# A change to a kernel

A Trainium2 kernel in raw Bass. Each change is traced through the code before it is run; then its result is given, and at the end why.

## The inputs

From the reference program:

~~~python
kernel_name = 'mk_xattn_seq_d4_seqx_r8_01e98c'
~~~

The reference program's inputs, by name, type and shape:

~~~text
x: float32 [16, 128, 256]
ctx_1024: float32 [16, 128, 128]
pos_1xS: int32 [1, 128]
mask_BxS_ik0: int32 [16, 128]
mask_BxS2_bk0: bool [16, 128]
L0_xattn_W_mem: float32 [256, 128]
L0_xattn_W_gate: float32 [256, 512]
L0_xattn_b_gate: float32 [256]
L0_xattn_norm_w: float32 [256]
L1_xattn_ln_in_w: float32 [256]
L1_xattn_ln_post_attn_w: float32 [256]
L1_xattn_ln_post_cross_w: float32 [256]
L1_xattn_v_qkv: float32 [256, 768]
L1_xattn_l_qkv: float32 [256, 768]
L1_xattn_v_dense: float32 [256, 256]
L1_xattn_l_dense: float32 [256, 256]
L1_xattn_cq_w: float32 [256, 128]
L1_xattn_ckv_w: float32 [128, 256]
L1_xattn_cdense_w: float32 [128, 256]
L1_xattn_v_gate: float32 [256, 688]
L1_xattn_v_up: float32 [256, 688]
L1_xattn_v_down: float32 [688, 256]
L1_xattn_l_gate: float32 [256, 688]
L1_xattn_l_up: float32 [256, 688]
L1_xattn_l_down: float32 [688, 256]
L2_xattn_ln_q_g: float32 [256]
L2_xattn_ln_q_b: float32 [256]
L2_xattn_Wq: float32 [256, 1024]
L2_xattn_Wkv: float32 [128, 2048]
L2_xattn_Wo: float32 [1024, 256]
L2_xattn_attn_gate: float32 [1]
L2_xattn_ln_ff_g: float32 [256]
L2_xattn_ln_ff_b: float32 [256]
L2_xattn_W1: float32 [256, 1024]
L2_xattn_W2: float32 [1024, 256]
L2_xattn_ff_gate: float32 [1]
L3_xattn_ln_q_g: float32 [256]
L3_xattn_ln_q_b: float32 [256]
L3_xattn_Wq: float32 [256, 1024]
L3_xattn_Wkv: float32 [128, 2048]
L3_xattn_Wo: float32 [1024, 256]
L3_xattn_attn_gate: float32 [1]
L3_xattn_ln_ff_g: float32 [256]
L3_xattn_ln_ff_b: float32 [256]
L3_xattn_W1: float32 [256, 1024]
L3_xattn_W2: float32 [1024, 256]
L3_xattn_ff_gate: float32 [1]
~~~

## The kernel

This version passes the check below. Parts that the changes do not touch are left out, as marked.

~~~python
from contextlib import ExitStack
import numpy as np
import concourse.bass as bass
from concourse import mybir
F32 = mybir.dt.float32
BF16 = mybir.dt.bfloat16
I32 = mybir.dt.int32
U8 = mybir.dt.uint8
ALU = mybir.AluOpType
ACT = mybir.ActivationFunctionType
AX_X = mybir.AxisListType.X
P = 128
B = 16
D = 256
DC = D // P
ROWS = 2
UNITS = 2
ITERS = B // (ROWS * UNITS)
TOK = ROWS * P
BANKS = 8
BANK = 512
HEADS = 16
QUAD = 4
GROUPS = HEADS // QUAD
HD1 = D // HEADS
HDC = P // HEADS
HD2 = 64
INNER = HEADS * HD2
IC = INNER // P
EXPERTS = 2
FF1 = 688
F1C = -(-FF1 // P)
FF2 = 1024
F2C = FF2 // P
ROPE_BASE = 10000.0
# ... lines 36 to 42 stand in the diff
    table, at = {}, 0
    for name, chunks, width in parts:
# ... lines 45 to 50 left out
W1B, W1B_COLS = layout([("gate0", DC, F1C * P), ("up0", DC, F1C * P), ("gate1", DC, F1C * P),
                        ("up1", DC, F1C * P), ("down0", F1C, D), ("down1", F1C, D)])
W2A, W2A_COLS = layout([("q", DC, INNER), ("kv", 1, 2 * INNER), ("o", IC, D)])
W2B, W2B_COLS = layout([("w1", DC, FF2), ("w2", F2C, D)])
WA_COLS = max(W1A_COLS, W2A_COLS)
# ... lines 56 to 110 stand in the diff
    "out0": "tanh gated fused stats aggr square mean eps rstd",
    "norm_self": "stats aggr square mean eps pow rstd xn", "norm_mlp": "stats aggr square mean eps pow rstd xn",
# ... lines 113 to 164 stand in the diff
            return ctx.enter_context(nc.sbuf_tensor(name, shape, dt))
        sems = {}
        for kind, events in EVENTS.items():
            for e in events:
                sems[kind, e] = ctx.enter_context(nc.semaphore(f"{kind}_{e}"))
        def sem(name):
            return ctx.enter_context(nc.semaphore(name))
        consts_in = sem("consts_in")
        weights_att = sem("weights_att")
        weights_ff = sem("weights_ff")
        x_in = [sem(f"x_in{u}") for u in range(UNITS)]
        xT_in = [sem(f"xT_in{u}") for u in range(UNITS)]
        ctx_in = [sem(f"ctx_in{u}") for u in range(UNITS)]
# ... lines 178 to 181 left out
        zeroed = sem("zeroed")
        primed = sem("primed")
# ... lines 184 to 186 left out
        w_att = sb("w_att", [P, WA_COLS])
        w_ff = sb("w_ff", [P, WF_COLS])
# ... lines 189 to 191 left out
        hT = [sb(f"hT{u}", [P, EXPERTS * F1C * TOK]) for u in range(UNITS)]
        kbd = [sb(f"kbd{u}", [P, IC * ROWS * 2 * P]) for u in range(UNITS)]
# ... lines 194 to 201 stand in the diff
        stats = sb("stats", [P, UNITS, ROWS, 6])
        aggr = sb("aggr", [P, UNITS, ROWS, 2])
# ... lines 204 to 212 left out
        head_rows = sb("head_rows", [P, 8 + HEADS])
# ... lines 214 to 221 left out
        media = p_ring[2][0:1, :].bitcast(U8)
# ... lines 223 to 228 left out
        ps = [ctx.enter_context(nc.psum_tensor(f"bank{k}", [P, BANK], F32)) for k in range(BANKS)]
# ... lines 230 to 240 left out
        def v_view(kind, u):
            w = head_width(kind) + 1
            at = ROWS * HEADS * (HD1 + 1) if kind == "cross" else 0
            return v[u][:, at:at + ROWS * HEADS * w].rearrange("p (b h w) -> p b h w", b=ROWS, h=HEADS)
        class View:
            pass
        views = []
        for u in range(UNITS):
# ... lines 249 to 253 left out
            w.coT = h[:, 1792:2048]
            w.qT2 = h[:, 0:IC * TOK].rearrange("p (m t) -> p m t", m=IC)
# ... lines 256 to 261 stand in the diff
            w.mix = o[u][:, 512:1024].rearrange("p (b d) -> p b d", b=ROWS)
            w.z = o[u][:, 1024:1536].rearrange("p (b d) -> p b d", b=ROWS)
            w.fused = o[u][:, 1536:2048].rearrange("p (b d) -> p b d", b=ROWS)
# ... lines 265 to 271 stand in the diff
            at = {"self": b * D, "cross": 512 + b * P, "media": b * INNER}[kind] + (1024 if kind != "media" else 0)
            return o[u][:, at + g * QUAD * w:at + (g + 1) * QUAD * w].rearrange("p (h w) -> p h w", w=w)
        def rows(it, u):
            return bass.ds(it * (UNITS * ROWS) + u * ROWS, ROWS)
# ... lines 276 to 293 stand in the diff
        FF_LOADS = {0: 1, 2: 2, 4: 3, 6: 4}
        CTX_BEFORE = {0: 0, 1: ITERS, 3: 2 * ITERS, 5: 3 * ITERS}
        block = ctx.enter_context(nc.Block())
        @block.sync
        def _(sp):
            for dst, src in ((rope_tab, "rope_tab"), (token, "token"), (pos_i, "pos"), (tt, "tt"), (media, "media"),
                             (gates, "gates"), (ident, "ident"), (causal, "causal"), (head_rows, "head_rows"),
                             (vec, "vec"), (rows0, "rows0")):
                sp.dma_start(dst[:, :] if len(dst.shape) == 2 else dst[:, :, :], dram[src]).then_inc(consts_in, 16)
            sp.dma_start(w_ff[:, 0:W0_COLS], dram["w0"]).then_inc(weights_ff, 16)
            sp.dma_start(w_att[:, 0:W1A_COLS], dram["w1a"]).then_inc(weights_att, 16)
            for (kind, event), n in PRIME.items():
                if n:
                    sp.sem_inc(sems[kind, event], n)
            sp.sem_inc(primed, 1)
            def load_ctx(ph, it, u, reader):
# ... lines 310 to 340 stand in the diff
        @block.tensor
        def _(pe):
            def mm(dst, lhsT, rhs, first, last):
                return pe.matmul(dst, lhsT, rhs, start=first, stop=last)
            def done(ins, s):
                ins.then_inc(sems[s[0], "mm"], 1)
            def turn(s, dst_of, blocks):
                bank = ps[dst_of]
                for i, src in enumerate(blocks):
                    t = pe.transpose(bank[:, i * P:(i + 1) * P], src, ident[:])
                done(t, s)
# ... lines 352 to 410 left out
            def v1(ph, it, s, bank):
# ... lines 412 to 418 left out
            def qkT(ph, it, s, bank):
                u, at = s[1], 0 if s[0] == "qT" else D
# ... lines 421 to 427 stand in the diff
                    wait(pe, ph, it, ("qT", u), "copied")
                    wait(pe, ph, it, ("kT", u), "copied")
                    mm(bank[:, :], ident16[:, :], causal16[:, :].unsqueeze(1).broadcast_to([P, QUAD, P]), True, False)
                    t = mm(bank[:, :], w.qT1[:, b, g // 2, :], w.k1[:, b, heads, :], False, True)
                elif kind == "cross":
                    wait(pe, ph, it, ("cq", u), "copied")
                    wait(pe, ph, it, ("ck", u), "copied")
                    t = mm(bank[:, :], w.cqT[:, b * P:(b + 1) * P], w.k1[:, b, heads, :], True, True)
                else:
                    wait(pe, ph, it, ("q2", u, g), "copied")
                    wait(pe, ph, it, ("k2", u, g), "copied")
                    settle(pe, "tensor")
                    mm(bank[:, :], ones16[0:1, :], media16[0:1, row(it, u, b), :].broadcast_to([1, QUAD, P]), True, False)
                    for m in (2 * g, 2 * g + 1):
                        half = (m % 2) * 2 * P
                        t = mm(bank[:, half:half + 2 * P], w.qT2[:, m, b * P:(b + 1) * P], w.k2[:, m, b, :, :],
# ... lines 444 to 460 stand in the diff
                u, b = s[1:]
                wait(pe, ph, it, s, "masked")
                turn(s, ph.bank[s], [xn[u][:, b, e, c * P:(c + 1) * P] for e in range(EXPERTS) for c in range(DC)])
            def dense(ph, it, s, bank):
                u = s[1]
                for b in range(ROWS):
                    wait(pe, ph, it, ("maskedT", u, b), "copied")
# ... lines 468 to 472 left out
            def nT(ph, it, s, bank):
                u = s[1]
                wait(pe, ph, it, ({1: "norm_cross", 3: "norm_q", 5: "norm_q", 4: "norm_ff", 6: "norm_ff"}[ph.index], u), "xn")
# ... lines 476 to 482 left out
            def ctx_here(ph, it, u):
                pe.wait_ge(ctx_in[u], it * 16 + 16 * (CTX_BEFORE[ph.index] + 1))
            def ck(ph, it, s, bank):
                u = s[1]
                ctx_here(ph, it, u)
                done(mm(bank[:, 0:TOK], weight(w_att, W1A, "ckv")[:, 0, 0:P], ctxT[u][:, :], True, True), s)
            def cv(ph, it, s, bank):
                u = s[1]
                for b in range(ROWS):
                    t = mm(bank[:, b * P:(b + 1) * P], ctxT[u][:, b * P:(b + 1) * P],
                           weight(w_att, W1A, "ckv")[:, 0, P:2 * P], True, True)
# ... lines 494 to 501 stand in the diff
                wait(pe, ph, it, ("coT", u), "copied")
                for b in range(ROWS):
# ... lines 504 to 506 left out
            def hidden1(ph, it, s, bank):
                u, e, j = s[1:]
                wait(pe, ph, it, ("xvT" if e == 0 else "xlT", u), "copied")
# ... lines 510 to 543 left out
            def v2(ph, it, s, bank):
                u, b, j = s[1:]
                at = INNER + j * BANK
                done(mm(bank[:, :], ctxT[u][:, b * P:(b + 1) * P], weight(w_att, W2A, "kv")[:, 0, at:at + BANK],
# ... lines 548 to 555 stand in the diff
                wait(pe, ph, it, ("oT2", u, ROWS - 1, 1), "copied")
                for b in range(ROWS):
# ... lines 558 to 561 left out
            def w1(ph, it, s, bank):
                u, j = s[1:]
                wait(pe, ph, it, ("nT", u), "copied")
# ... lines 565 to 570 left out
            def w2(ph, it, s, bank):
                u = s[1]
                wait(pe, ph, it, ("w1", u, F2C // 2 - 1), "gelu")
# ... lines 574 to 578 left out
            stages = dict(memT=memT, mem=mem, score0=score0, turn0=turn0, mix0=mix0, mixT=mixT, gate0=gate0,
                          xvT=expertT, xlT=expertT, qk=qk, v1=v1, qT=qkT, kT=qkT, scores=scores, turn=turn_p,
                          values=values, maskedT=maskedT, dense=dense, nT=nT, cq=cq, ck=ck, cv=cv, coT=coT,
                          cdense=cdense, gate1=hidden1, up1=hidden1, down=down, q2=q2, k2=k2, v2=v2, oT2=oT2,
                          wo=wo, w1=w1, w2=w2)
            pe.wait_ge(consts_in, 16 * 11)
# ... lines 585 to 606 stand in the diff
                ins.then_inc(sems[s[0], event], 1)
            def copy(ph, it, s, dst, src):
                wait(dve, ph, it, s, "mm")
                done(dve.tensor_copy(dst, src), s, "copied")
            def mem(ph, it, s, bank):
                copy(ph, it, s, views[s[1]].mem, bank[:, :].rearrange("p (b d) -> p b d", b=ROWS))
            def score0(ph, it, s, bank):
# ... lines 614 to 617 left out
            def mix0(ph, it, s, bank):
                u = s[1]
                wait(dve, ph, it, ("score0", u), "exp")
# ... lines 621 to 640 left out
            def out0(ph, it, s, bank):
# ... lines 642 to 647 left out
                dve.wait_ge(x_in[u], it * 16 + 16)
                done(dve.scalar_tensor_tensor(out=w.fused, in0=w.z, scalar=0.5, in1=w.x0, op0=ALU.mult, op1=ALU.add),
                     s, "fused")
                wait(dve, ph, it, s, "fused")
                spread(ph, it, s, lambda b: w.fused[:, b, :])
            def norm(ph, it, s, bank):
                u = s[1]
# ... lines 655 to 663 stand in the diff
                        for e in range(EXPERTS):
                            t = dve.tensor_scalar(xn[u][:, b, e:e + 1, :], x_b, rstd[:, u, b, e:e + 1], None, ALU.mult)
# ... lines 666 to 671 left out
            def qk(ph, it, s, bank):
# ... lines 673 to 680 left out
                dve.tensor_tensor(by_cos, heads, rope[:, 0:1, :].broadcast_to([P, n, HD1]), ALU.mult)
                dve.tensor_tensor(by_sin[:, :, 0:half], heads[:, :, half:HD1],
# ... lines 683 to 715 stand in the diff
                done(dve.reciprocal(rinv[:, i % 2, :], r[:, :, w - 1]), s, "rinv")
                wait(dve, ph, it, s, "rinv")
# ... lines 718 to 720 left out
            def dense(ph, it, s, bank):
# ... lines 722 to 724 left out
                done(dve.tensor_tensor(x_u, bank[:, :].rearrange("p (b d) -> p b d", b=ROWS), x_u, ALU.add), s, "added")
            def up1(ph, it, s, bank):
                u, e, j = s[1:]
                wait(dve, ph, it, ("gate1", u, e, j), "silu")
# ... lines 729 to 739 left out
            def end(ph, it, s, bank):
                u = s[1]
                x_u = x_all[:, rows(it, u), :]
                if ph.index == 0:
                    wait(dve, ph, it, ("out0", u), "rstd")
                    for b in range(ROWS):
                        t = dve.scalar_tensor_tensor(out=x_all[:, row(it, u, b), :], in0=views[u].fused[:, b:b + 1, :],
# ... lines 747 to 753 stand in the diff
                    t = dve.tensor_tensor(x_u, r, x_u, ALU.add)
                else:
                    n = {("wo", 2): 0, ("w2", 2): 1, ("wo", 3): 2, ("w2", 3): 3}[job[0], ph.layer]
                    t = dve.scalar_tensor_tensor(out=x_u, in0=r, scalar=tgates[:, n:n + 1], in1=x_u,
# ... lines 758 to 764 stand in the diff
            dve.wait_ge(setup_v, 1)
            dve.tensor_scalar(pos_f[:, 1, :], pos_f[:, 0, :], 0.0, float(P), ALU.is_lt, ALU.mult).then_inc(setup_v, 1)
# ... lines 767 to 775 left out
            dve.tensor_tensor(vm[:, :, 0], vm[:, :, 0], vm[:, :, 1], ALU.mult).then_inc(setup_v, 1)
            dve.wait_ge(setup_v, 8)
            dve.tensor_scalar(vm[:, :, 1], vm[:, :, 0], -1.0, 1.0, ALU.mult, ALU.add).then_inc(setup_v, 1)
            dve.tensor_scalar(media16[:, :, :], media[:, :].rearrange("p (b t) -> p b t", b=B), 0.0, MASKED,
                              ALU.is_equal, ALU.mult).then_inc(setup_v, 1)
# ... lines 781 to 785 left out
            dve.memset(eps[:, 1, :], EPS_LN).then_inc(setup_v, 1)
            dve.wait_ge(setup_pe, 1)
# ... lines 788 to 801 stand in the diff
                ins.then_inc(sems[s[0], event], 1)
            def copy(ph, it, s, dst, src, scale=1.0, event="copied", func=ACT.Copy):
                wait(act, ph, it, s, "mm")
                done(act.activation(dst, src, func, scale=scale), s, event)
            def memT(ph, it, s, bank):
                copy(ph, it, s, views[s[1]].memT, bank[:, :].rearrange("p (c t) -> p c t", c=DC), D ** -0.5)
            def score0(ph, it, s, bank):
# ... lines 809 to 818 left out
            def out0(ph, it, s, bank):
                w = views[s[1]]
                wait(act, ph, it, ("gate0", s[1]), "biased")
# ... lines 822 to 830 left out
            def v1(ph, it, s, bank):
                copy(ph, it, s, v_view("self", s[1])[:, :, :, 0:HD1],
                     bank[:, :].rearrange("p (b h d) -> p b h d", b=ROWS, h=HEADS))
# ... lines 834 to 848 stand in the diff
                     bank[:, :].rearrange("p (e c t) -> p e c t", e=EXPERTS, c=DC))
            def nT(ph, it, s, bank):
# ... lines 851 to 878 left out
            def v2(ph, it, s, bank):
# ... lines 880 to 882 left out
            def oT2(ph, it, s, bank):
# ... lines 884 to 886 left out
            def w1(ph, it, s, bank):
                u, j = s[1:]
# ... lines 889 to 906 stand in the diff
                ins.then_inc(sems[s[0], event], 1)
            def to_rstd(ph, it, s, bank):
# ... lines 909 to 929 left out
            def qk(ph, it, s, bank):
                u, b = s[1:]
                wait(pool, ph, it, s, "halves")
# ... lines 933 to 960 stand in the diff
    if rows_to > k:
        w = np.concatenate([w, np.zeros((rows_to - k, n), w.dtype)])
# ... lines 963 to 994 left out
    kinds = a["mask_BxS_ik0"].T
# ... lines 996 to 1009 left out
    given, dram = {}, {}
# ... lines 1011 to 1013 left out
        dram[name] = nc.dram_tensor(f"in_{name}", array.shape, mybir.dt.from_np(array.dtype), kind="ExternalInput").ap()
# ... lines 1015 to 1018 left out
~~~

## The check

Each version is built for the chip and then run in the instruction-level simulator with its race detector on. The run must end, and the outputs must be finite and agree with the reference within bounds. A version can fail by a data race, a semaphore race, a deadlock, NaN or inf, wrong values, a read of memory that it has not written, or a refusal by the build. The simulator fills memory that was never written with NaN and refuses most reads of bytes that still belong to an earlier tile. The race detector takes semaphore waits and drains, with what follows from them, as order. Queue order serves between TensorE's matmuls and transposes, except in the row-tile case below; on another engine it does not order a compute instruction's write after an earlier compute instruction's read, whatever the distance. It also counts as data races, when nothing orders them, two engines on one PSUM bank and 32-partition quadrant, reads included; two matmuls from different row tiles of one tiling mode into one bank and quadrant; and two Pool instructions in which different Q7 cores both read or both write the same 16 partitions, the cores being counted from each operand's start partition. A wait on an engine's compute instruction covers its earlier compute instructions. Most reads of SBUF or PSUM bytes last written under another tensor's name are refused, padding included.

## Change 1, to the kernel above

~~~diff
--- before.py
+++ after.py
@@ -36,7 +36,8 @@
 EPS_RMS = 1e-6
 EPS_LN = 1e-5
 MASKED = -(2.0 ** 100)
-P_RING = 3
+P_RING = 4
+PT_RING = 2
 SKEW_T = 2
 SKEW_O = 3
 def layout(parts):
@@ -56,55 +57,87 @@
 WF_COLS = max(W0_COLS, W1B_COLS, W2B_COLS)
 VEC = {n: DC * i for i, n in enumerate(
     ["self_w", "cross_w", "mlp_w", "q_g2", "q_b2", "ff_g2", "ff_b2", "q_g3", "q_b3", "ff_g3", "ff_b3"])}
-def both(*kinds):
-    return [(k, u) for k in kinds for u in range(UNITS)]
-def attention_order(kind):
-    groups = [(u, b, g) for u in range(UNITS) for b in range(ROWS) for g in range(GROUPS)]
-    steps = []
+A_, B_ = range(UNITS)
+def here(*steps):
+    return [(s, 0) for s in steps]
+def ahead(*steps):
+    return [(s, 1) for s in steps]
+def attention(streams):
+    groups = [(kind, u, b, g) for kind, u in streams for b in range(ROWS) for g in range(GROUPS)]
+    slots = []
     for i in range(len(groups) + SKEW_O):
+        slot = []
         if i < len(groups):
-            steps.append(("scores", kind, i) + groups[i])
+            slot += here(("scores",) + groups[i])
         if 0 <= i - SKEW_T < len(groups):
-            steps.append(("turn", kind, i - SKEW_T) + groups[i - SKEW_T])
+            slot += here(("turn",) + groups[i - SKEW_T])
         if 0 <= i - SKEW_O < len(groups):
-            steps.append(("values", kind, i - SKEW_O) + groups[i - SKEW_O])
-    return steps
+            slot += here(("values",) + groups[i - SKEW_O])
+        slots.append(slot)
+    return slots
+def weave(slots, *sides):
+    filled = [list(slot) for slot in slots]
+    for steps, first, last in sides:
+        n = last - first + 1
+        for i, s in enumerate(steps):
+            filled[first + i * n // len(steps)].append(s)
+    return [s for slot in filled for s in slot]
 def steps_memory():
-    return both("load", "memT", "mem", "score0", "turn0", "mix0", "mixT", "gate0", "out0", "end")
+    def first(u):
+        return [(k, u) for k in ("memT", "mem", "score0", "turn0", "mix0")]
+    def second(u):
+        return [(k, u) for k in ("mixT", "gate0", "out0", "end")]
+    return (weave([here(s) for s in second(A_)], (here(*first(B_)), 0, 3))
+            + weave([here(s) for s in second(B_)], (ahead(*first(A_)), 0, 3)))
 def steps_self():
-    s = both("load", "norm_self", "xvT", "xlT")
-    for u in range(UNITS):
-        s += [("qk", u, 0), ("qk", u, 1), ("v1", u)]
-    s += both("qT", "kT")
-    s += attention_order("self")
-    for u in range(UNITS):
-        s += [("maskedT", u, 0), ("maskedT", u, 1)]
-    s += both("dense")
-    s += both("norm_cross", "nT", "cq", "ck", "cv")
-    s += attention_order("cross")
-    s += both("coT", "cdense", "end")
-    return s
+    def pre(u):
+        return [("xvT", u), ("xlT", u), ("qk", u, 0), ("qk", u, 1), ("v1", u), ("kT", u), ("qT", u)]
+    def mid(u):
+        return [("maskedT", u, 0), ("maskedT", u, 1), ("dense", u), ("norm_cross", u), ("ck", u), ("cv", u),
+                ("nT", u), ("cq", u)]
+    def tail(u):
+        return [("coT", u), ("cdense", u), ("end", u)]
+    n = ROWS * GROUPS
+    return weave(attention([("self", A_), ("self", B_), ("cross", A_), ("cross", B_)]),
+                 (here(*pre(B_)), 0, n - 2),
+                 (here(*mid(A_)), n + SKEW_O, 2 * n - 2),
+                 (here(*mid(B_)), 2 * n + SKEW_O, 3 * n - 2),
+                 (here(*tail(A_)), 3 * n + SKEW_O, 3 * n + SKEW_O + 2),
+                 (ahead(("norm_self", A_), ("norm_self", B_)), 3 * n, 3 * n + 1),
+                 (ahead(*pre(A_)), 3 * n + SKEW_O + 2, 4 * n + SKEW_O - 1),
+                 (here(*tail(B_)), 4 * n + SKEW_O - 1, 4 * n + SKEW_O - 1))
 def steps_mlp1():
-    s = both("norm_mlp", "xvT", "xlT")
-    for u in range(UNITS):
-        for e in range(EXPERTS):
-            for j in range(F1C // 2):
-                s += [("gate1", u, e, j), ("up1", u, e, j)]
-    return s + both("down", "end")
+    def hidden(u):
+        return [(k, u, e, j) for e in range(EXPERTS) for j in range(F1C // 2) for k in ("gate1", "up1")]
+    h = len(hidden(A_))
+    return weave([here(s) for s in hidden(A_) + hidden(B_) + [("down", A_), ("down", B_)]],
+                 (here(("xvT", B_), ("xlT", B_)), 0, h - 4),
+                 (ahead(("norm_mlp", A_), ("norm_mlp", B_)), h, h + 2),
+                 (here(("end", A_)), 2 * h + 1, 2 * h + 1),
+                 (ahead(("xvT", A_), ("xlT", A_)), 2 * h, 2 * h),
+                 (here(("end", B_)), 2 * h + 1, 2 * h + 1))
 def steps_attn2():
-    s = both("load", "norm_q", "nT")
-    for u in range(UNITS):
-        s += [("q2", u, j) for j in range(IC // 2)] + [("k2", u, j) for j in range(IC // 2)]
-        s += [("v2", u, b, j) for b in range(ROWS) for j in range(2)]
-    s += attention_order("media")
-    for u in range(UNITS):
-        s += [("oT2", u, b, j) for b in range(ROWS) for j in range(2)]
-    return s + both("wo", "end")
+    def pre(u):
+        return ([("nT", u)] + [("k2", u, j) for j in range(IC // 2)]
+                + [("v2", u, b, j) for b in range(ROWS) for j in range(2)] + [("q2", u, j) for j in range(IC // 2)])
+    def tail(u):
+        return [("oT2", u, b, j) for b in range(ROWS) for j in range(2)] + [("wo", u), ("end", u)]
+    n = ROWS * GROUPS
+    return weave(attention([("media", A_), ("media", B_)]),
+                 (here(*pre(B_)), 0, n - 2),
+                 (here(*tail(A_)), n + SKEW_O, n + SKEW_O + 2),
+                 (ahead(("norm_q", A_), ("norm_q", B_)), n, n + 1),
+                 (ahead(*pre(A_)), n + SKEW_O + 2, 2 * n + SKEW_O - 1),
+                 (here(*tail(B_)), 2 * n + SKEW_O - 1, 2 * n + SKEW_O - 1))
 def steps_ff2():
-    s = both("norm_ff", "nT")
-    for u in range(UNITS):
-        s += [("w1", u, j) for j in range(F2C // 2)]
-    return s + both("w2", "end")
+    def hidden(u):
+        return [("w1", u, j) for j in range(F2C // 2)]
+    h = F2C // 2
+    return weave([here(s) for s in hidden(A_) + hidden(B_) + [("w2", A_), ("w2", B_)]],
+                 (here(("nT", B_)), 0, 0),
+                 (ahead(("norm_ff", A_), ("norm_ff", B_)), 1, h - 1),
+                 (ahead(("nT", A_)), 2 * h - 1, 2 * h - 1),
+                 (here(("end", A_), ("end", B_)), 2 * h + 1, 2 * h + 1))
 EVENTS = {
     "memT": "mm copied", "mem": "mm copied", "score0": "mm max exp", "turn0": "mm copied",
     "mix0": "mm rinv normed", "mixT": "mm copied", "gate0": "mm biased",
@@ -113,52 +146,62 @@
     "norm_cross": "stats aggr square mean eps rstd xn", "norm_q": "stats aggr eps rstd xn",
     "norm_ff": "stats aggr eps rstd xn",
     "xvT": "mm copied", "xlT": "mm copied", "qk": "mm halves sum", "v1": "mm copied", "qT": "mm copied",
-    "kT": "mm copied", "scores": "mm max exp", "turn": "mm copied", "values": "mm rinv normed",
-    "maskedT": "masked mm copied", "dense": "mm added", "nT": "mm copied", "cq": "mm copied", "ck": "mm copied",
+    "kT": "mm flat copied", "scores": "mm max exp", "turn": "mm copied", "values": "mm rinv normed",
+    "maskedT": "masked mm copied", "dense": "mm added", "nT": "mm copied", "cq": "mm copied", "ck": "mm flat copied",
     "cv": "mm copied", "coT": "mm copied", "cdense": "mm", "gate1": "mm silu", "up1": "mm h",
     "down": "mm", "q2": "mm copied", "k2": "mm copied", "v2": "mm copied", "oT2": "mm copied",
     "wo": "mm", "w1": "mm gelu", "w2": "mm", "end": "done",
 }
 EVENTS = {kind: events.split() for kind, events in EVENTS.items()}
-EMPTIED = {k: e[-1] for k, e in EVENTS.items()} | {"qk": "halves"}
+EMPTIED = {k: e[-1] for k, e in EVENTS.items()} | {"qk": "halves", "kT": "flat", "ck": "flat"}
 LAST = {"cdense", "down", "wo", "w2"}
 class Phase:
-    def __init__(self, index, layer, steps, before):
-        self.index, self.layer, self.steps = index, layer, steps
+    def __init__(self, index, layer, body, before):
+        self.index, self.layer, self.body = index, layer, body
+        self.prologue = [s for s, early in body if early]
+        self.own = [s for s, early in body if not early]
         self.of_kind, self.place = {}, {}
-        for s in steps:
+        for s in self.prologue + self.own:
             n = self.of_kind.get(s[0], 0)
             self.place[s] = n
             self.of_kind[s[0]] = n + 1
         self.base = dict(before)
         self.after = {k: before.get(k, 0) + ITERS * self.of_kind.get(k, 0) for k in {*before, *self.of_kind}}
-        jobs = [s for s in steps if "mm" in EVENTS.get(s[0], ())]
+        jobs = [s for s, _ in body if "mm" in EVENTS[s[0]]]
         self.bank = {s: i % BANKS for i, s in enumerate(jobs)}
-        last = {self.bank[s]: s for s in jobs}
-        self.held_by = {}
-        now = {}
-        for s in jobs:
-            k = self.bank[s]
-            self.held_by[s] = (now[k], 0) if k in now else (last[k], 1)
-            now[k] = s
-    def count(self, step, event, it, back=0):
+    def count(self, step, event, it):
         kind = step[0]
-        per = self.of_kind[kind]
         before = PRIME.get((kind, event), 0) + self.base.get(kind, 0)
-        return it * per + (before + self.place[step] + 1 - back * per)
+        return it * self.of_kind[kind] + (before + self.place[step] + 1)
     def earlier(self, step, n):
-        same = [s for s in self.steps if s[0] == step[0]]
+        same = sorted((s for s in self.place if s[0] == step[0]), key=self.place.get)
         at = self.place[step] - n
         return same[at % len(same)], -(at // len(same))
 PHASES = []
-for _layer, _steps in [(0, steps_memory()), (1, steps_self()), (1, steps_mlp1()), (2, steps_attn2()),
-                       (2, steps_ff2()), (3, steps_attn2()), (3, steps_ff2())]:
-    PHASES.append(Phase(len(PHASES), _layer, _steps, PHASES[-1].after if PHASES else {}))
+for _layer, _body in [(0, steps_memory()), (1, steps_self()), (1, steps_mlp1()), (2, steps_attn2()),
+                      (2, steps_ff2()), (3, steps_attn2()), (3, steps_ff2())]:
+    PHASES.append(Phase(len(PHASES), _layer, _body, PHASES[-1].after if PHASES else {}))
+def between(ph):
+    new = [(ph, 0, s) for s in ph.prologue] if ph else []
+    if ph is None or ph.index:
+        old = PHASES[ph.index - 1 if ph else -1]
+        done, out, places = 0, [], len(old.prologue)
+        for s, early in old.body:
+            if not early:
+                out.append((old, ITERS - 1, s))
+                continue
+            places -= 1
+            until = len(new) if not places else -(-len(new) * (len(old.prologue) - places) // len(old.prologue))
+            out += new[done:until]
+            done = until
+        return out
+    return new
 PRIME = {(k, EMPTIED[k]): max(ph.of_kind.get(k, 0) for ph in PHASES) for k in EVENTS}
 for _k in LAST:
     del PRIME[_k, "mm"]
-for _k in ("cv", "v2", "mem", "values"):
-    PRIME[_k, "mm"] = max(ph.of_kind.get(_k, 0) for ph in PHASES)
+for _k, _e in (("cv", "mm"), ("v2", "mm"), ("mem", "mm"), ("gate0", "mm"), ("out0", "fused"), ("kT", "copied"),
+               ("ck", "copied"), ("qk", "sum"), ("nT", "mm"), ("xlT", "mm")):
+    PRIME[_k, _e] = max(ph.of_kind.get(_k, 0) for ph in PHASES)
 def build(nc, dram, out):
     with ExitStack() as ctx:
         def sb(name, shape, dt=F32):
@@ -194,8 +237,8 @@
         v = [sb(f"v{u}", [P, ROWS * HEADS * (HD2 + 1)]) for u in range(UNITS)]
         o = [sb(f"o{u}", [P, ROWS * INNER]) for u in range(UNITS)]
         p_ring = [sb(f"p{i}", [P, BANK]) for i in range(P_RING)]
-        pT_ring = [sb(f"pT{i}", [P, BANK]) for i in range(P_RING)]
-        nmax = sb("nmax", [P, P_RING + 1, QUAD])
+        pT_ring = [sb(f"pT{i}", [P, BANK]) for i in range(PT_RING)]
+        nmax = sb("nmax", [P, P_RING, QUAD])
         rinv = sb("rinv", [P, 2, QUAD])
         rsum0 = sb("rsum0", [P, UNITS, ROWS])
         rinv0 = sb("rinv0", [P, UNITS, ROWS])
@@ -256,6 +299,8 @@
             w.oT2 = w.qT2
             w.h1 = h[:, :].rearrange("p (e f t) -> p e f t", e=EXPERTS, f=F1C)
             w.h2 = h[:, 0:F2C * TOK].rearrange("p (f t) -> p f t", f=F2C)
+            w.k_flat = h[:, 512:1024]
+            w.ck_flat = h[:, 2048:2304]
             w.k1 = kbd[u][:, :].rearrange("p (b h t) -> p b h t", b=ROWS, h=HEADS)
             w.k2 = kbd[u][:, :].rearrange("p (m b s t) -> p m b s t", m=IC, b=ROWS, s=2)
             w.x0 = o[u][:, 0:512].rearrange("p (b d) -> p b d", b=ROWS)
@@ -265,7 +310,7 @@
             w.xT0 = h[:, 0:512].rearrange("p (c t) -> p c t", c=DC)
             w.memT = h[:, 512:1024].rearrange("p (c t) -> p c t", c=DC)
             w.mixT = h[:, 1024:1536].rearrange("p (b c t) -> p b c t", b=ROWS, c=DC)
-            w.mem = v[u][:, 0:512].rearrange("p (b d) -> p b d", b=ROWS)
+            w.mem = kbd[u][:, 0:512].rearrange("p (b d) -> p b d", b=ROWS)
             views.append(w)
         def out_of(kind, u, b, g):
             w = head_width(kind)
@@ -276,18 +321,25 @@
         def row(it, u, b):
             return bass.ds(it * (UNITS * ROWS) + (u * ROWS + b), 1)
         def wait(eng, ph, it, step, event, back=0):
-            eng.wait_ge(sems[step[0], event], ph.count(step, event, it, back))
+            eng.wait_ge(sems[step[0], event], ph.count(step, event, it - back))
         def settle(eng, name):
             eng.sem_inc(settled[name], 1)
-        def phase_start(eng, ph):
-            if ph.index:
-                eng.wait_ge(sems["end", "done"], PRIME["end", "done"] + ph.base["end"])
-            else:
-                eng.wait_ge(primed, 1)
-        def unit_free(eng, ph, it, u):
-            wait(eng, ph, it, ("end", u), "done", back=1)
-        def final(ph, s):
-            return [t for t in ph.steps if t[0] in (LAST | {"out0"}) and t[1] == s[1]][-1]
+        def final(ph, u):
+            return [s for s in ph.own if s[0] in LAST and s[1] == u][0]
+        def run(eng, stages, ready=None):
+            for ph in PHASES:
+                if ready:
+                    ready(ph)
+                for p, it, s in between(ph):
+                    if s[0] in stages:
+                        stages[s[0]](p, it, s, ps[p.bank[s]] if s in p.bank else None)
+                with eng.Fori(0, ITERS - 1) as it:
+                    for s, early in ph.body:
+                        if s[0] in stages:
+                            stages[s[0]](ph, it + early, s, ps[ph.bank[s]] if s in ph.bank else None)
+            for p, it, s in between(None):
+                if s[0] in stages:
+                    stages[s[0]](p, it, s, ps[p.bank[s]] if s in p.bank else None)
         VECTOR_SETUP = 17
         SCALAR_SETUP = 1
         ATT_LOADS = {1: 1, 3: 2, 5: 3}
@@ -310,31 +362,47 @@
                 wait(sp, ph, it, reader, "mm", back=1)
                 sp.dma_start(ctxT[u][:, :].rearrange("p (b t) -> p b t", b=ROWS),
                              dram["ctxT"][:, rows(it, u), :]).then_inc(ctx_in[u], 16)
+            def ended(ph):
+                wait(sp, ph, ITERS - 1, ("end", B_), "done")
             for ph in PHASES:
-                phase_start(sp, ph)
-                if ph.index == 1:
-                    sp.dma_start(w_ff[:, 0:W1B_COLS], dram["w1b"]).then_inc(weights_ff, 16)
-                if ph.index in (2, 4):
-                    sp.dma_start(w_att[:, 0:W2A_COLS], dram["w2a" if ph.index == 2 else "w3a"])\
-                      .then_inc(weights_att, 16)
-                if ph.index in (3, 5):
-                    sp.dma_start(w_ff[:, 0:W2B_COLS], dram["w2b" if ph.index == 3 else "w3b"])\
-                      .then_inc(weights_ff, 16)
-                if ph.index in (2, 4):
-                    continue
-                with sp.Fori(0, ITERS) as it:
-                    for u in range(UNITS):
-                        if ph.index == 0:
-                            unit_free(sp, ph, it, u)
-                            sp.dma_start(views[u].x0, dram["x"][:, rows(it, u), :]).then_inc(x_in[u], 16)
+                if ph.index == 0:
+                    with sp.Fori(0, ITERS) as it:
+                        for u in range(UNITS):
+                            wait(sp, ph, it, ("gate0", u), "mm", back=1)
                             sp.dma_start(views[u].xT0, dram["xT"][:, :, bass.ds(it * (UNITS * TOK) + u * TOK, TOK)])\
                               .then_inc(xT_in[u], 16)
                             load_ctx(ph, it, u, ("mem", u))
-                        elif ph.index == 1:
+                            wait(sp, ph, it, ("out0", u), "fused", back=1)
+                            sp.dma_start(views[u].x0, dram["x"][:, rows(it, u), :]).then_inc(x_in[u], 16)
+                if ph.index == 1:
+                    for u in range(UNITS):
+                        wait(sp, PHASES[0], ITERS - 1, ("mem", u), "mm")
+                        load_ctx(ph, 0, u, ("cv", u))
+                    ended(PHASES[0])
+                    sp.dma_start(w_ff[:, 0:W1B_COLS], dram["w1b"]).then_inc(weights_ff, 16)
+                    with sp.Fori(1, ITERS) as it:
+                        for u in range(UNITS):
                             load_ctx(ph, it, u, ("cv", u))
-                        elif ph.index in (3, 5):
-                            load_ctx(ph, it, u, ("v2", u, ROWS - 1, 1))
-                        else:
+                    ended(ph)
+                    sp.dma_start(w_att[:, 0:W2A_COLS], dram["w2a"]).then_inc(weights_att, 16)
+                if ph.index in (3, 5):
+                    reader = lambda u: ("v2", u, ROWS - 1, 1)
+                    for u in range(UNITS):
+                        before, last = (PHASES[1], ("cv", u)) if ph.index == 3 else (PHASES[3], reader(u))
+                        wait(sp, before, ITERS - 1, last, "mm")
+                        load_ctx(ph, 0, u, reader(u))
+                    ended(PHASES[ph.index - 1])
+                    sp.dma_start(w_ff[:, 0:W2B_COLS], dram["w2b" if ph.index == 3 else "w3b"])\
+                      .then_inc(weights_ff, 16)
+                    with sp.Fori(1, ITERS) as it:
+                        for u in range(UNITS):
+                            load_ctx(ph, it, u, reader(u))
+                    if ph.index == 3:
+                        ended(ph)
+                        sp.dma_start(w_att[:, 0:W2A_COLS], dram["w3a"]).then_inc(weights_att, 16)
+                if ph.index == 6:
+                    with sp.Fori(0, ITERS) as it:
+                        for u in range(UNITS):
                             wait(sp, ph, it, ("end", u), "done")
                             sp.dma_start(out[:, rows(it, u), :], x_all[:, rows(it, u), :]).then_inc(out_done, 16)
             sp.wait_ge(out_done, 16 * ITERS * UNITS)
@@ -421,7 +489,7 @@
                 wait(pe, ph, it, ("qk", u, ROWS - 1), "sum")
                 turn(s, ph.bank[s], [qk_of(u, b)[:, at + c * P:at + (c + 1) * P] for b in range(ROWS) for c in range(DC)])
             def scores(ph, it, s, bank):
-                kind, i, u, b, g = s[1:]
+                kind, u, b, g = s[1:]
                 w = views[u]
                 heads = slice(g * QUAD, (g + 1) * QUAD)
                 if kind == "self":
@@ -444,17 +512,16 @@
                                False, m % 2 == 1)
                 done(t, s)
             def turn_p(ph, it, s, bank):
-                i = s[2]
                 wait(pe, ph, it, ("scores",) + s[1:], "exp")
-                turn(s, ph.bank[s], [p_ring[i % P_RING][:, j * P:(j + 1) * P] for j in range(QUAD)])
+                turn(s, ph.bank[s], [p_ring[ph.place[s] % P_RING][:, j * P:(j + 1) * P] for j in range(QUAD)])
             def values(ph, it, s, bank):
-                kind, i, u, b, g = s[1:]
+                kind, u, b, g = s[1:]
                 wait(pe, ph, it, ("turn",) + s[1:], "copied")
                 if (b, g) == (0, 0):
                     wait(pe, ph, it, {"self": ("v1", u), "cross": ("cv", u), "media": ("v2", u, ROWS - 1, 1)}[kind], "copied")
                 w = head_width(kind) + 1
                 for j in range(QUAD):
-                    t = mm(bank[:, j * w:(j + 1) * w], pT_ring[i % P_RING][:, j * P:(j + 1) * P],
+                    t = mm(bank[:, j * w:(j + 1) * w], pT_ring[ph.place[s] % PT_RING][:, j * P:(j + 1) * P],
                            v_view(kind, u)[:, b, g * QUAD + j, :], True, True)
                 done(t, s)
             def maskedT(ph, it, s, bank):
@@ -494,8 +561,7 @@
                 done(t, s)
             def coT(ph, it, s, bank):
                 u = s[1]
-                wait(pe, ph, it, ("values", "cross", UNITS * ROWS * GROUPS - 1 - (UNITS - 1 - u) * ROWS * GROUPS,
-                                  u, ROWS - 1, GROUPS - 1), "normed")
+                wait(pe, ph, it, ("values", "cross", u, ROWS - 1, GROUPS - 1), "normed")
                 turn(s, ph.bank[s], [o[u][:, 1536 + b * P:1536 + (b + 1) * P] for b in range(ROWS)])
             def cdense(ph, it, s, bank):
                 u = s[1]
@@ -548,8 +614,7 @@
                         True, True), s)
             def oT2(ph, it, s, bank):
                 u, b, j = s[1:]
-                i = (u * ROWS + b) * GROUPS + GROUPS - 1
-                wait(pe, ph, it, ("values", "media", i, u, b, GROUPS - 1), "normed")
+                wait(pe, ph, it, ("values", "media", u, b, GROUPS - 1), "normed")
                 turn(s, ph.bank[s], [o[u][:, b * INNER + m * P:b * INNER + (m + 1) * P] for m in range(4 * j, 4 * j + 4)])
             def wo(ph, it, s, bank):
                 u = s[1]
@@ -585,22 +650,47 @@
             pe.wait_ge(setup_v, 5)
             pe.matmul(ps[0][:, 0:2 * HD1], pos_hot, rope_tab[:], start=True, stop=True).then_inc(setup_pe, 1)
             pe.wait_ge(setup_v, VECTOR_SETUP)
+            pe.wait_ge(primed, 1)
+            holder = {}
+            def job(ph, it, s):
+                k = ph.bank[s]
+                if k in holder:
+                    p, when, held = holder[k]
+                    if held[0] in LAST:
+                        held = ("end", held[1])
+                    wait(pe, p, when, held, EMPTIED[held[0]])
+                    if s[0] == "scores" and held[0] in ("q2", "k2"):
+                        settle(pe, "tensor")
+                stages[s[0]](ph, it, s, ps[k])
+                holder[k] = (ph, it, s)
+            def apart(ph, it, s):
+                if s not in ph.bank:
+                    return
+                if s in ph.prologue and it == 0 and s == [t for t in ph.prologue if t in ph.bank][0]:
+                    if ph.index in ATT_LOADS:
+                        pe.wait_ge(weights_att, 16 * ATT_LOADS[ph.index])
+                        pe.wait_ge(zeroed, 1 if ph.index == 1 else 2)
+                    else:
+                        pe.wait_ge(weights_ff, 16 * FF_LOADS[ph.index])
+                job(ph, it, s)
             for ph in PHASES:
-                phase_start(pe, ph)
-                if ph.index in ATT_LOADS:
-                    pe.wait_ge(weights_att, 16 * ATT_LOADS[ph.index])
-                    if ph.index < 5:
-                        pe.wait_ge(zeroed, 1 if ph.index == 1 else 2)
-                else:
-                    pe.wait_ge(weights_ff, 16 * FF_LOADS[ph.index])
-                with pe.Fori(0, ITERS) as it:
-                    for s in ph.steps:
+                for p, when, s in between(ph):
+                    apart(p, when, s)
+                for k, (p, when, s) in holder.items():
+                    if s[0] in LAST:
+                        s = ("end", s[1])
+                        if (s, 0) in p.body and p is ph:
+                            continue
+                    wait(pe, p, when, s, EMPTIED[s[0]])
+                left = {ph.bank[s]: (s, early) for s, early in ph.body if s in ph.bank}
+                with pe.Fori(0, ITERS - 1) as it:
+                    holder = {k: (ph, it + (early - 1), s) for k, (s, early) in left.items()}
+                    for s, early in ph.body:
                         if s in ph.bank:
-                            prev, back = ph.held_by[s]
-                            if prev[0] in LAST:
-                                prev = ("end", prev[1])
-                            wait(pe, ph, it, prev, EMPTIED[prev[0]], back)
-                            stages[s[0]](ph, it, s, ps[ph.bank[s]])
+                            job(ph, it + early, s)
+                holder = {k: (ph, ITERS - 2 + early, s) for k, (s, early) in left.items()}
+            for p, when, s in between(None):
+                apart(p, when, s)
         @block.vector
         def _(dve):
             def done(ins, s, event):
@@ -655,9 +745,17 @@
                 if s[0] == "norm_cross":
                     wait(dve, ph, it, ("dense", u), "added")
                 else:
-                    unit_free(dve, ph, it, u)
+                    wait(dve, PHASES[ph.index - 1], it, ("end", u), "done")
                 spread(ph, it, s, lambda b: x_all[:, row(it, u, b), :])
                 wait(dve, ph, it, s, "rstd")
+                if s[0] == "norm_self":
+                    wait(dve, ph, it, ("nT", u), "mm", back=1)
+                elif s[0] == "norm_mlp":
+                    wait(dve, ph, it, ("xlT", u), "mm", back=1)
+                elif s[0] == "norm_cross":
+                    wait(dve, ph, it, ("maskedT", u, ROWS - 1), "mm")
+                else:
+                    wait(dve, ph, it, ("nT", u), "mm", back=1)
                 for b in range(ROWS):
                     x_b = x_all[:, row(it, u, b), :]
                     if s[0] in ("norm_self", "norm_mlp"):
@@ -683,33 +781,15 @@
                                   rope[:, 1:2, 0:half].broadcast_to([P, n, half]), ALU.mult)
                 done(dve.tensor_tensor(by_sin[:, :, half:HD1], heads[:, :, 0:half],
                                        rope[:, 1:2, half:HD1].broadcast_to([P, n, half]), ALU.mult), s, "halves")
-            def kT(ph, it, s, bank):
-                u = s[1]
+            def scores(ph, it, s, bank):
                 wait(dve, ph, it, s, "mm")
-                k = P // HD1
-                for b in range(ROWS):
-                    t = dve.tensor_tensor(
-                        views[u].k1[:, b, :, :].rearrange("p (c h) t -> p c h t", c=DC),
-                        bank[:, b * D:(b + 1) * D].rearrange("p (c t) -> p c t", c=DC).unsqueeze(2).broadcast_to([P, DC, k, P]),
-                        head_rows[:, 0:k].unsqueeze(1).unsqueeze(3).broadcast_to([P, DC, k, P]), ALU.mult)
-                done(t, s, "copied")
-            def ck(ph, it, s, bank):
-                u = s[1]
-                wait(dve, ph, it, s, "mm")
-                for b in range(ROWS):
-                    t = dve.tensor_tensor(
-                        views[u].k1[:, b, :, :], bank[:, b * P:(b + 1) * P].unsqueeze(1).broadcast_to([P, HEADS, P]),
-                        head_rows[:, 8:8 + HEADS].unsqueeze(2).broadcast_to([P, HEADS, P]), ALU.mult)
-                done(t, s, "copied")
-            def scores(ph, it, s, bank):
-                i = s[2]
-                wait(dve, ph, it, s, "mm")
-                done(dve.tensor_reduce(nmax[:, i % (P_RING + 1), :], bank[:, :].rearrange("p (h t) -> p h t", h=QUAD),
+                done(dve.tensor_reduce(nmax[:, ph.place[s] % P_RING, :], bank[:, :].rearrange("p (h t) -> p h t", h=QUAD),
                                        AX_X, ALU.max, negate=True), s, "max")
             def turn(ph, it, s, bank):
-                copy(ph, it, s, pT_ring[s[2] % P_RING][:, :], bank[:, :])
+                copy(ph, it, s, pT_ring[ph.place[s] % PT_RING][:, :], bank[:, :])
             def values(ph, it, s, bank):
-                kind, i, u, b, g = s[1:]
+                kind, u, b, g = s[1:]
+                i = ph.place[s]
                 w = head_width(kind) + 1
                 r = bank[:, 0:QUAD * w].rearrange("p (h w) -> p h w", w=w)
                 wait(dve, ph, it, s, "mm")
@@ -747,7 +827,7 @@
                                                      scalar=rstd[:, u, b, 0:1], in1=rows0[:, 1:2, :],
                                                      op0=ALU.mult, op1=ALU.mult)
                     return done(t, s, "done")
-                job = final(ph, s)
+                job = final(ph, u)
                 wait(dve, ph, it, job, "mm")
                 r = ps[ph.bank[job]][:, :].rearrange("p (b d) -> p b d", b=ROWS)
                 if ph.layer == 1:
@@ -758,7 +838,7 @@
                                                  op0=ALU.mult, op1=ALU.add)
                 done(t, s, "done")
             stages = dict(mem=mem, score0=score0, mix0=mix0, gate0=gate0, out0=out0, norm_self=norm, norm_cross=norm,
-                          norm_mlp=norm, norm_q=norm, norm_ff=norm, qk=qk, kT=kT, ck=ck, scores=scores, turn=turn,
+                          norm_mlp=norm, norm_q=norm, norm_ff=norm, qk=qk, scores=scores, turn=turn,
                           values=values, dense=dense, up1=up1, k2=k2, end=end)
             dve.wait_ge(consts_in, 16 * 11)
             dve.tensor_copy(pos_f[:, 0, :], pos_i[:, :]).then_inc(setup_v, 1)
@@ -788,14 +868,11 @@
             dve.tensor_copy(rope[:, :, :], ps[0][:, 0:2 * HD1].rearrange("p (a d) -> p a d", a=2)).then_inc(setup_v, 1)
             dve.wait_ge(setup_v, VECTOR_SETUP)
             dve.wait_ge(setup_a, SCALAR_SETUP)
-            for ph in PHASES:
-                phase_start(dve, ph)
-                if ph.index == 3:
-                    dve.wait_ge(zeroed, 2)
-                with dve.Fori(0, ITERS) as it:
-                    for s in ph.steps:
-                        if s[0] in stages:
-                            stages[s[0]](ph, it, s, ps[ph.bank[s]] if s in ph.bank else None)
+            dve.wait_ge(primed, 1)
+            def ready(ph):
+                if ph.index in (1, 3):
+                    dve.wait_ge(zeroed, 1 if ph.index == 1 else 2)
+            run(dve, stages, ready)
         @block.scalar
         def _(act):
             def done(ins, s, event):
@@ -834,15 +911,21 @@
             def qT(ph, it, s, bank):
                 copy(ph, it, s, views[s[1]].qT1, bank[:, :].rearrange("p (b c t) -> p b c t", b=ROWS, c=DC), HD1 ** -0.5)
             def scores(ph, it, s, bank):
-                i = s[2]
+                i = ph.place[s]
                 wait(act, ph, it, s, "max")
                 before, back = ph.earlier(("turn",) + s[1:], P_RING)
                 wait(act, ph, it, before, "copied", back)
                 for j in range(QUAD):
                     part = slice(j * P, (j + 1) * P)
                     t = act.activation(p_ring[i % P_RING][:, part], bank[:, part], ACT.Exp,
-                                       bias=nmax[:, i % (P_RING + 1), j:j + 1])
+                                       bias=nmax[:, i % P_RING, j:j + 1])
                 done(t, s, "exp")
+            def kT(ph, it, s, bank):
+                wait(act, ph, it, s, "copied", back=1)
+                copy(ph, it, s, views[s[1]].k_flat, bank[:, :], event="flat")
+            def ck(ph, it, s, bank):
+                wait(act, ph, it, s, "copied", back=1)
+                copy(ph, it, s, views[s[1]].ck_flat, bank[:, 0:TOK], event="flat")
             def maskedT(ph, it, s, bank):
                 u, b = s[1:]
                 copy(ph, it, s, views[u].oT1[:, b, :, :, :],
@@ -889,18 +972,15 @@
                 copy(ph, it, s, views[u].h2[:, 2 * j:2 * j + 2, :], bank[:, :].rearrange("p (f t) -> p f t", f=2),
                      event="gelu", func=ACT.Gelu)
             stages = dict(memT=memT, score0=score0, turn0=turn0, mixT=mixT, out0=out0, xvT=expertT, xlT=expertT,
-                          v1=v1, qT=qT, scores=scores, maskedT=maskedT, nT=nT, cq=cq, cv=cv, coT=coT, gate1=gate1,
+                          v1=v1, qT=qT, kT=kT, ck=ck, scores=scores, maskedT=maskedT, nT=nT, cq=cq, cv=cv, coT=coT, gate1=gate1,
                           q2=q2, v2=v2, oT2=oT2, w1=w1)
             act.wait_ge(consts_in, 16 * 11)
             act.activation(tgates[:, :], gates[:, :], ACT.Tanh).then_inc(setup_a, 1)
-            for ph in PHASES:
-                phase_start(act, ph)
+            act.wait_ge(primed, 1)
+            def ready(ph):
                 if ph.index in (1, 3):
                     act.wait_ge(zeroed, 1 if ph.index == 1 else 2)
-                with act.Fori(0, ITERS) as it:
-                    for s in ph.steps:
-                        if s[0] in stages:
-                            stages[s[0]](ph, it, s, ps[ph.bank[s]] if s in ph.bank else None)
+            run(act, stages, ready)
         @block.gpsimd
         def _(pool):
             def done(ins, s, event):
@@ -933,28 +1013,45 @@
                 done(pool.tensor_tensor(qk_of(u, b), *rot_of(u, b), ALU.add), s, "sum")
             def maskedT(ph, it, s, bank):
                 u, b = s[1:]
-                i = (u * ROWS + b) * GROUPS + GROUPS - 1
-                wait(pool, ph, it, ("values", "self", i, u, b, GROUPS - 1), "normed")
+                wait(pool, ph, it, ("values", "self", u, b, GROUPS - 1), "normed")
                 done(pool.tensor_tensor(xn[u][:, b, :, :],
                                         o[u][:, 1024 + b * D:1024 + (b + 1) * D].unsqueeze(1).broadcast_to([P, EXPERTS, D]),
                                         vm_here[:, u, b, :].unsqueeze(2).broadcast_to([P, EXPERTS, D]), ALU.mult),
                      s, "masked")
-            stages = dict(out0=to_rstd, norm_self=to_rstd, norm_mlp=to_rstd, norm_cross=to_rstd, norm_q=to_rstd,
+            def spread_keys(ph, it, s, flat, per_chunk, rows_of):
+                u = s[1]
+                wait(pool, ph, it, s, "flat")
+                for b in range(ROWS):
+                    chunks = HEADS // per_chunk
+                    dst = views[u].k1[:, b, :, :].rearrange("p (c h) t -> p c h t", c=chunks)
+                    src = flat[:, b * chunks * P:(b + 1) * chunks * P].rearrange("p (c t) -> p c t", c=chunks)
+                    for c in range(chunks):
+                        t = pool.tensor_tensor(dst[:, c, :, :], src[:, c:c + 1, :].broadcast_to([P, per_chunk, P]),
+                                               rows_of.unsqueeze(2).broadcast_to([P, per_chunk, P]), ALU.mult)
+                done(t, s, "copied")
+            def kT(ph, it, s, bank):
+                wait(pool, ph, it, ("scores", "cross", s[1], ROWS - 1, GROUPS - 1), "exp", back=1)
+                spread_keys(ph, it, s, views[s[1]].k_flat, P // HD1, head_rows[:, 0:P // HD1])
+            def ck(ph, it, s, bank):
+                wait(pool, ph, it, ("scores", "self", s[1], ROWS - 1, GROUPS - 1), "exp")
+                spread_keys(ph, it, s, views[s[1]].ck_flat, HEADS, head_rows[:, 8:8 + HEADS])
+            stages = dict(kT=kT, ck=ck, out0=to_rstd, norm_self=to_rstd, norm_mlp=to_rstd, norm_cross=to_rstd, norm_q=to_rstd,
                           norm_ff=to_rstd, qk=qk, maskedT=maskedT)
             pool.wait_ge(setup_v, VECTOR_SETUP)
-            for ph in PHASES:
-                phase_start(pool, ph)
-                if ph.index in (1, 3):
+            pool.wait_ge(primed, 1)
+            def ready(ph):
+                if ph.index == 0:
                     for u in range(UNITS):
-                        for kind in (("self", "cross") if ph.index == 1 else ("media",)):
+                        for kind in ("self", "cross"):
                             t = pool.memset(v_view(kind, u)[:, :, :, head_width(kind)], 1.0)
-                        if ph.index == 3:
-                            t = pool.memset(kbd[u][:, :], 0.0)
                     t.then_inc(zeroed, 1)
-                with pool.Fori(0, ITERS) as it:
-                    for s in ph.steps:
-                        if s[0] in stages:
-                            stages[s[0]](ph, it, s, None)
+                if ph.index == 3:
+                    wait(pool, PHASES[1], ITERS - 1, ("end", B_), "done")
+                    for u in range(UNITS):
+                        pool.memset(v_view("media", u)[:, :, :, HD2], 1.0)
+                        t = pool.memset(kbd[u][:, :], 0.0)
+                    t.then_inc(zeroed, 1)
+            run(pool, stages, ready)
 def by_chunk(w, rows_to=None):
     k, n = w.shape
     rows_to = rows_to or k
~~~

### Trace

1. Hunks in order.
- `P_RING` 3→4; `PT_RING` = 2 is new.
- Step lists become woven bodies of `here`/`ahead` steps; `ahead` runs with `it + 1`.
- `kT` and `ck` gain a `flat` event, and `EMPTIED` follows it.
- `Phase` gains `prologue`, `own`, `body`; `held_by` goes.
- `between(ph)` merges the old phase's last trip with the next phase's prologue.
- `PRIME` gains several events.
- `pT_ring` is resized; `k_flat`, `ck_flat` land in `h`; `mem` moves from `v` to `kbd`.
- `phase_start` and `unit_free` go; `run` is new.
- Sync loads wait on single readers.
- PE tracks `holder` per bank.
- `norm` gets waits before writing `xn`.
- `kT`/`ck` split into an ACT copy and Pool multiplies.
- Pool memsets move to `ready`.

2. Space: `p_ring` gains one 2 KiB buffer and `pT_ring` loses one. `nmax` keeps four rows. Growth is nil.

3. Do the rings hold?
- Slot i issues scores i, turn i−2, values i−3. ACT waits `turn` i−4 `copied` before writing `p_ring[i % 4]`, and 32 and 16 groups are both multiples of 4.
- DVE's copy for turn i into `pT_ring[i % 2]` waits turn i `mm`. Values i−2 went in slot i+1, before turn i in slot i+2. MATMULs complete in program order (the Trainium skill, TensorE page), so the old read is done.
- `nmax[i % 4]`: PE scores i follows turn i−3, which waited `exp` i−3. The rings close.

4. Do counts agree with execution order? `place` numbers the prologue first. For `nT` in attn2, A is ahead and B is here, so the increments run A0, B0, A1, B1. `count` is `it * of_kind + PRIME + base + place + 1`. At `it` = −1 it is at most base + PRIME, so first-trip waits pass on priming. `xvT`, `qk` and `memT` follow the same order.

5. Is `kbd` safe as `mem`, then `k1`? In phase 1 the Pool `kT` wait on cross scores passes on priming at it 0. It also waits `flat`, whose copy waits `kT` `mm`, which is later on PE than the phase 0 `mix0` read of `mem`. The order stands. The Pool operands (`k_flat`, `head_rows`, `k1`) are all SBUF, legal for an engine without PSUM.

6. Phase 0's `fused`: `end` reads it on DVE, and the next `out0` rewrites it on DVE. Sync no longer waits `end`. But DVE `mix0` of the next trip follows `end`, PE `mixT` waits its `normed`, and DVE `gate0` waits PE `gate0` `mm`. That chain covers the read.

7. Weight reloads: `w1b` follows `ended(PHASES[0])`, `w2a` follows `ended` of phase 1, `w3a` follows phase 3. PE waits the load counts at the first prologue job. Pool's memset for phase 3 waits phase 1's `end` B, and DVE and ACT wait `zeroed` 2. No cycle appears.

8. Transition 2→3, through `between`. Phase 2 has 4 early places and phase 3's prologue has 15 steps (`norm_q` A, B, `nT` A, four `k2`, four `v2`, four `q2`). `until` goes 4, 8, 12, 15. `q2` A starts at index 11, in the third place, slot 2h, after `down` A. `q2` writes `qT2 = h[:, 0:2048]`, and its copy waits a `q2` `mm` issued after `down` A has read `h1`. This transition keeps the buffers apart.

9. Transition 3→4 places three steps among 15 places (`until` 1 first, 2 at the sixth, 3 at the eleventh). `nT` A arrives after phase 3's own uses of A's normalised input. It closes.

10. Transition 4→5: does the same spreading still respect buffers?
- The `steps_ff2` body has h = 4. Slots 0–3 hold `w1` A, 4–7 `w1` B, 8 `w2` A, 9 `w2` B. The early places are slot 1 (`norm_ff` A), slot 2 (`norm_ff` B), slot `2 * h - 1` = 7 (`nT` A).
- `len(old.prologue)` = 3 and `len(new)` = 15. First place: `places` = 2, `until` = ceil(15·1/3) = 5. Second: 10. Third: 15.
- So slot 1 carries `norm_q` A, `norm_q` B, `nT` A, `k2` A 0, `k2` A 1 of phase 5. Slot 2 carries the other two `k2` and `v2` 0–2. Slot 7 carries the last `v2` and `q2` A 0–3.
- `w2` A of phase 4, it 3, comes in slot 8, after all four `q2` A.

11. What do `q2` A and `w2` A share? `w.qT2 = h[:, 0:IC * TOK]` is columns 0–2047 of `h[A]`. `w.h2 = h[:, 0:F2C * TOK]` is also columns 0–2047 of `h[A]`. ACT `w1` writes `h2` with Gelu, and `w2` contracts over it; the body of `w2` is partly left out, but its wait on the last `w1` `gelu` is printed. ACT's `q2` copy is left out too; `scores` reads `w.qT2[:, m, ...]` after `q2` `copied`, so that copy fills `qT2`.

12. Is ACT's write ordered against PE's `w2` A read? `w2` waits ("w1", A, 3) `gelu`, which precedes `q2` on ACT. The remaining order is the bank wait.
- Phase 4 jobs: `w1A0` 0, `nT` B 1, `w1A1`–`w1A3` 2–4, `w1B0`–`w1B3` 5–8, `nT` A 9, `w2` A 10, so bank 2.
- Phase 5 has 48 + 13 + 5 + 13 + 5 = 84 jobs. Tail B is 79–83, `q2` A 3 and 2 are 78 and 77, values 15 is 76, `q2` A 1 and 0 are 75 and 74. Their banks are 6, 5, 3, 2 for j = 3, 2, 1, 0.
- `w2` A therefore waits `q2` A 0 `copied`, which even guarantees that two of its chunks are already overwritten. Nothing printed makes PE wait for `q2` A 1–3 `copied`. ACT's writes of those chunks and PE's reads in `w2` A have no semaphore between them in that direction: a data race, with wrong data beside it.

13. Same transition, `nT` A in slot 1: `w1` A 2 and 3 of phase 4 follow in slots 2 and 3. If `nT` goes to one buffer per unit (the destination is left out), `k2` A 0 makes PE wait for the new copy, so those `w1` would read replaced data in a fixed order: wrong values without a race.

14. Transition 5→6 is like 3→4. After phase 6, `between(None)` adds no new steps.

15. Weighing: steps 3–9 close. Step 12 is structural, present on every schedule, and rests on two printed views of the same bytes. The detector would meet it in the 4→5 transition, before outputs are compared. Wrong values (steps 12, 13) also follow but are judged later. The forecast is a data race on `h[A]` between ACT's `q2` copies and PE's `w2` reads.

Verdict before the run: it fails with a data race (chance of passing: 6 in 100).

### Result

The version failed with a data race.

~~~text
RaceCondition: Single-core race (core 0)
WRITE(xT0) without proper synchronization with prior op READ(xT0) which is PE instruction #3996, but this WRITE is only synchronized with PE instructions through #3989.
Prior Instruction I-3951 :  PE Matmult out=[dt.float32@bank3_set+256:[[512, 128], [1, 256]]] in=[dt.float32@xT0_set:[[1024, 128], [1, 256]], dt.float32@w_ff_set+640:[[9216, 128], [1, 128]]] start_tensor_calc=True stop_tensor_calc=False tile_size=(128, 128) tile_position=(0, 0) 
Current Instruction I-9357 : ACT Activation wait:S[nT_mm]>=27 out=[dt.float32@xT0_set:[[1024, 128], [1, 256]]] in=[dt.float32@bank7_set:[[512, 128], [1, 256]], dt.float32@vec_set+16:[[22, 128], [1, 1]], dt.float32@vec_set+14:[[22, 128], [1, 1]], 0] func=ActivationFunctionType.Identity 
~~~

## Trying a fix

Step 13 found it: `nT_mm` >= 27 and `vec_set+14` mark phase 5's `nT` A writing `xT0` while `w1` A 2 (`bank3`, `w_ff_set+640`) still reads it. A repair can move that prologue behind `w1` A, and step 12's `q2` behind `w2` A.

~~~diff
--- before.py
+++ after.py
@@ -136,6 +136,6 @@
     return weave([here(s) for s in hidden(A_) + hidden(B_) + [("w2", A_), ("w2", B_)]],
                  (here(("nT", B_)), 0, 0),
-                 (ahead(("norm_ff", A_), ("norm_ff", B_)), 1, h - 1),
-                 (ahead(("nT", A_)), 2 * h - 1, 2 * h - 1),
+                 (ahead(("norm_ff", A_), ("norm_ff", B_)), h, h + 1),
+                 (ahead(("nT", A_)), 2 * h, 2 * h),
                  (here(("end", A_), ("end", B_)), 2 * h + 1, 2 * h + 1))
 EVENTS = {
~~~

In 4→5, `nT` A now lands in slot 4, behind all `w1` A, and every `q2` A in slot 8, behind `w2` A, so their `mm` waits cover the old reads. Banks shift: `w2` A takes 1, `nT` A takes 2, and the traced bank waits form no cycle. Counts still run A, B. Transition 5→6 and the final values have not been reached by a run, and left-out bodies may hide another fault, but a pass is likelier. Chance of passing: 80 in 100.

The patched version passed the check.

The pass confirms that with the early places of `steps_ff2` moved, and with them phase 5's `nT` A and `q2` A in the 4→5 transition, neither the reported race nor another one appears, 5→6 and the outputs included; the patched version was not run on a chip. It cures the fault and gives up an overlap: on every trip of the `Fori` loop `nT` A now follows `w2` A, and `norm_ff` A and B move from slots 1 and 2 to slots 4 and 5, though only the 4→5 transition needed moving. `between` still spreads by count, without regard to buffers.

## Why change 1 failed

The check's rule decides: a wait on an engine's compute instruction covers its compute instructions up to the one waited for, not later ones. So a wait on `nT` `mm` cannot cover a `w1` that PE issues after that `nT`. Before the change `phase_start` held every engine until the old phase's last `end`. A chip could be harmed, since the Trainium skill's architecture page says engines run in parallel and synchronise only through semaphores; not run.

The trace in hindsight. The forecast of a data race was right, but by another pair: steps 12 and 15 blamed `q2` against `w2` on `h[A]`. Step 10's recount of `between` decided it, and step 13 found the real pair of steps.

Step 13 is false in "wrong values without a race": the run reported a race. Its ground, "`k2` A 0 makes PE wait for the new copy", rested on the left-out body of `k2`. The `kv` weights have one chunk, and `v2` multiplies them with `ctxT`, so `k2` likely needs no `nT`. The destination of `nT`, also left out, is settled by the message as `xT0`.

Step 15's "a data race on `h[A]`" named the wrong tensor. The pair of step 12 rests on the printed views and waits, with the body of `w2` partly and ACT's `q2` copy wholly left out, and no run reported it. The patched version lacks it: all four `q2` A fall in slot 8, after `w2` A.

To carry over. When a phase's prologue is spread over the previous phase's last trip, list the merged order and check that each overwriting step is held by a wait that covers the last read of its buffer. A wait on the producer's matmul covers that matmul and what PE issued before it, not what PE issues later.
